# A change to a kernel

A Trainium2 kernel in raw Bass. Each change is traced through the code before it is run; then its result is given, and at the end why.

## The inputs

From the reference program:

~~~python
kernel_name = 'mk_gnn_resnorm_d2_gnn_r8_10e588'
~~~

The reference program's inputs, by name, type and shape:

~~~text
x: float32 [2500, 256]
src: int32 [82500]
dst: int32 [82500]
edge_type_8: int32 [82500]
edge_weight1: float32 [82500, 1]
L0_gnn_basis: float32 [2, 8, 256, 256]
L0_gnn_coeff: float32 [2, 8, 8]
L0_gnn_bias: float32 [2, 256]
L1_gnn_W_in: float32 [256, 256]
L1_gnn_b_in: float32 [256]
L1_gnn_W_agg: float32 [3, 256, 256]
L1_gnn_W_self: float32 [3, 256, 256]
L1_gnn_b_hid: float32 [3, 256]
L1_gnn_W_out: float32 [256, 256]
L1_gnn_b_out: float32 [256]
~~~

## The kernel

This version passes the check below. Parts that the changes do not touch are left out, as marked.

~~~python
from contextlib import ExitStack
import concourse.bass as bass
from concourse import mybir
F32 = mybir.dt.float32
BF16 = mybir.dt.bfloat16
F32R = mybir.dt.float32r
U8 = mybir.dt.uint8
F16 = mybir.dt.float16
I32 = mybir.dt.int32
ALU = mybir.AluOpType
ACT = mybir.ActivationFunctionType
AX = mybir.AxisListType.X
N = 2500
# ... lines 14 to 16 left out
T = 645
LASTP = E - (T - 1) * 128
TA = 3
NA = 215
SW = 10
TW = SW * TA
NW = 22
ZC = 144
NB = 320
NS = 8 * NB
JB = 20
PB = 125
CH = 500
NC = 5
NG = 16
# ... lines 32 to 34 left out
NR = 8
EARLY = 8
# ... lines 37 to 43 stand in the diff
def edge_rows(t):
    return 128 if t < T - 1 else LASTP
def apply_plan():
    plan = ({}, {})
# ... lines 48 to 55 stand in the diff
    plan, a = {}, 0
    for n in range(2 * T):
        while a < T and n >= 90 + a * 1.5 and not T - 10 <= n < T:
            plan.setdefault(n, []).append(a)
# ... lines 60 to 64 left out
    assert a == T
    return plan
def chores_by(t):
# ... lines 68 to 75 stand in the diff
def program(nc, x, ramp, ramp_col, srcT, dstT, etT, wT, large, small, basis, coeff, bias, W_in, b_in, W_agg, W_self,
            b_rows, W_out, b_out, out):
# ... lines 78 to 81 left out
    Ad = dram("Ad", (N + 16, NS), U8)
# ... lines 83 to 85 left out
    with ExitStack() as ctx:
        def sb(n, s, d):
            return ctx.enter_context(nc.sbuf_tensor(n, s, d))
        def sem(name):
            return ctx.enter_context(nc.semaphore(name))
        size = {F32: 4, I32: 4, BF16: 2, F16: 2, U8: 1}
        def lay(reg, *items):
            off, got = 0, []
            for shape, dt in items:
                n = 1
                for s in shape:
                    n *= s
                nb = (n * size[dt] + 31) // 32 * 32
                assert off + nb <= reg.shape[1] * 4, (shape, off + nb)
                v = reg[:, off // 4:(off + nb) // 4]
                v = (v if dt == F32 else v.bitcast(dt))[:, 0:n]
                if len(shape) == 2:
                    v = v.rearrange("p (a b) -> p a b", b=shape[1])
                elif len(shape) == 3:
                    v = v.rearrange("p (a b c) -> p a b c", b=shape[1], c=shape[2])
                got.append(v)
                off += nb
            return got
        wts = sb("wts", [128, 8, 2, 256], F32)
        idn = sb("idn", [128, 128], F32)
        onef = sb("onef", [128, 128], F32)
# ... lines 112 to 119 left out
        bT = sb("bT", [128, 8], F32)
# ... lines 121 to 129 left out
        bai = sb("bai", [128, NW], I32)
        pd1 = sb("pd1", [128, NW], F32)
# ... lines 132 to 134 left out
        off = sb("off", [128, NA], I32)
        chk = sb("chk", [128, 16], F32)
        flag = sb("flag", [128, 1], I32)
        st = sb("st", [128, 4, 6], F32)
# ... lines 139 to 164 stand in the diff
        s_iota, s_prep, s_idn, s_zero, s_chk, s_red, s_flag = (
            sem("s_" + n) for n in ("iota", "prep", "idn", "zero", "chk", "red", "flag"))
        s_land = [sem(f"s_land{i}") for i in range(NG)]
        s_sel, s_sum = sem("s_sel"), sem("s_sum")
        s_za = sem("s_za")
        s_clear, s_carry1, s_prod, s_pg = sem("s_clear"), sem("s_carry1"), sem("s_prod"), sem("s_pg")
        s_hw, s_h1w, s_h1 = sem("s_hw"), sem("s_h1w"), sem("s_h1")
        s_xw = [sem("s_xw0"), sem("s_xw1")]
        s_res, s_bn, s_std, s_rec, s_x1, s_x1d = (sem("s_" + n) for n in ("res", "bn", "std", "rec", "x1", "x1d"))
# ... lines 174 to 180 stand in the diff
        s_x1b = [sem(f"s_x1b{i}") for i in range(4)]
        s_bias, s_out, s_y = sem("s_bias"), sem("s_outp"), sem("s_y")
        s_o, s_od = sem("s_o"), [sem(f"s_od{i}") for i in range(4)]
        (k_start, k_own, k_ix, k_rows, k_prod, k_z, k_x, k_tr, k_ht, k_mm, k_cp, k_row, k_st, k_back, k_y, k_bn, k_sq, k_gather, k_xd, k_md) = (
            sem("k_" + n) for n in ("start", "own", "ix", "rows", "prod", "z", "x", "tr", "ht", "mm", "cp", "row", "st", "back",
# ... lines 186 to 267 left out
        def row_base(e, ap, top):
            return e.value_load(ap, min_val=0, max_val=top)
        def dve_bases(e):
            e.tensor_copy(bai[:, :], ba[:, :]).then_inc(s_prep, 1)
            e.tensor_copy(off[:, :], offf).then_inc(s_prep, 1)
            e.tensor_scalar(ba2i[:, :], ba2[:, :], 8.0, None, ALU.mult).then_inc(s_prep, 1)
            e.tensor_scalar(pd1[:, 1:NW], pd1[:, 1:NW], -1.0, ip[:, 0:1], ALU.mult, ALU.add).then_inc(s_prep, 1)
# ... lines 275 to 280 stand in the diff
                    e.wait_ge(s_sum, n - NG + 1)
# ... lines 282 to 287 stand in the diff
                pair, rest = divmod(i_, 16)
                b, q = divmod(rest, 2)
# ... lines 290 to 318 left out
        def dve_counts(e, a):
            for u in range(0 if a == 0 else a + 2, min(T, a + 3)):
# ... lines 321 to 324 left out
                if u % TA == 0 and u > 0:
                    w = u // TA
# ... lines 327 to 337 stand in the diff
                if g == 0:
                    e.wait_ge(s_wts, 192)
                if g > 1:
                    e.wait_ge(s_h1w, g - 1)
                e.wait_ge(s_pg, gg + 1)
                e.tensor_tensor(hw[:, s, :], Pg[:, s, :], b1[:, :], ALU.add).then_inc(s_hw, 1)
            if l == 1 and k == 9:
                if g < 2:
                    e.wait_ge(s_h1w, NW)
                else:
                    e.wait_ge(s_x1, g - 1)
                e.wait_ge(s_pg, gg + 1)
                e.tensor_tensor(hw[:, s, :], Pg[:, s, :], b2[:, :], ALU.add).then_inc(s_hw, 1)
                e.wait_ge(s_xw[s], 16 * (g // 2 + 1))
                e.wait_ge(s_hw, gg + 1)
                e.tensor_tensor(hw[:, s, :], hw[:, s, :], xw[:, s, :], ALU.add).then_inc(s_res, 1)
                e.wait_ge(s_res, g + 1)
                e.bn_stats(st[:, s, :], hw[:, s, :]).then_inc(s_bn, 1)
                e.wait_ge(s_bn, 2 * g + 1)
                e.bn_aggr(sm[:, s, 0:2], st[:, s, :]).then_inc(s_bn, 1)
            if l == 1 and k == 10:
                e.wait_ge(s_std, g + 1)
                e.reciprocal(sm[:, s, 3:4], sm[:, s, 2:3]).then_inc(s_rec, 1)
                if g < 2:
                    e.wait_ge(s_h1, 16 * NW)
                else:
                    e.wait_ge(s_x1d, 16 * (g - 1))
# ... lines 365 to 370 stand in the diff
                e.wait_ge(s_prod, gg - 1)
            e.tensor_scalar(Ew[:, s, :], iot[:, :], pd1[:, g:g + 1], None, ALU.is_equal).then_inc(s_carry1, 1)
        def dve_add(e, l, w):
            g, wi = divmod(w, SW)
            wg = l * NA + w
            r = row_base(e, off[0:1, w:w + 1], 127)
            o = ZA[:, g % 2, :, bass.ds(r, 16)]
            if wi == 0:
                e.wait_ge(s_clear, 4 * (l * NW + g + 1))
            else:
                e.wait_ge(s_za, wg)
            e.wait_ge(s_sum, l * T + min(T, TA * w + TA))
            e.tensor_tensor(o, o, bank[2 + wg % 4][:, 0:256].rearrange("p (q c) -> p q c", c=16), ALU.add).then_inc(s_za, 1)
        def dve_layer(e, l):
            for t in range(T + (TAIL if l == 0 else 2)):
                n = l * T + t
                for u in range(0 if t == 0 else t + AHEAD - 1, min(T, t + AHEAD)):
                    v = l * T + u
                    if v >= NSS:
                        e.wait_ge(s_sum, v - NSS + 1)
# ... lines 391 to 402 left out
                        dve_weight(e, i)
# ... lines 404 to 411 stand in the diff
                e.wait_ge(s_bas0, 32)
            if m_ >= 8:
                e.wait_ge(s_w1p, m_ - 7)
            e.activation(diag[m_ % 8], idn[:, :], ACT.Copy, scale=cf[:, m_:m_ + 1]).then_inc(s_diag, 1)
# ... lines 416 to 428 left out
        def act_counts(e, a):
            w, i = divmod(a, TA)
            if i < TA - 1:
                return
            if w >= 4:
# ... lines 434 to 441 stand in the diff
                if gg > 1:
                    e.wait_ge(s_hw, gg - 1)
                e.wait_ge(s_prod, gg + 1)
                e.copy(Pg[:, s, :], bank[0][:, 0:256]).then_inc(s_pg, 1)
            if l == 0 and k == 9:
                if g > 1:
                    e.wait_ge(s_h1, 16 * (g - 1))
                e.wait_ge(s_hw, gg + 1)
                e.activation(h1w[:, s, :], hw[:, s, :], ACT.Relu).then_inc(s_h1w, 1)
            if l == 1 and k == 9:
                e.wait_ge(s_bn, 2 * g + 2)
                e.activation(sm[:, s, 2:3], sm[:, s, 1:2], ACT.Sqrt, bias=eps[:, 0:1]).then_inc(s_std, 1)
            if l == 1 and k == 11:
# ... lines 455 to 472 stand in the diff
                if t == 0:
# ... lines 474 to 479 left out
                for g, k in STEPS[l].get(t, []):
                    act_post(e, l, g, k)
                if l == 0 and t < 8 * WPE:
                    act_weight(e, t)
# ... lines 484 to 497 stand in the diff
            e.matmul(bank[6 + r % 2][:, :], diag[n % 8], bas0[:, b, :, :].rearrange("p k o -> p (k o)"), start=(b == 0),
                     stop=(b == 7)).then_inc(s_w1p, 1)
        def pe_counts(e, a):
            w, i = divmod(a, TA)
# ... lines 502 to 512 left out
        def pe_apply(e, l, g, k):
            W = (W1, W2)[l]
# ... lines 515 to 524 left out
            for q in range(2 * k, 2 * k + 2):
                c, r = divmod(q, 8)
                mm = e.matmul(bank[0][:, 0:256], ZA[:, s, q, 0:128], W[:, c, r * 256:(r + 1) * 256], start=(q == 0),
                              stop=(g == 0 and q == 15))
            if k == 7:
                if g > 0:
                    e.wait_ge(s_carry1, l * (NW - 1) + g)
# ... lines 532 to 543 stand in the diff
                mm.then_inc(s_x1t, 1)
            if k == 12:
                e.wait_ge(s_xT, g + 1)
                for mo in range(2):
                    for c in range(2):
# ... lines 549 to 554 stand in the diff
                return
            if wg > 3:
                e.wait_ge(s_za, wg - 3)
            e.wait_ge(s_sel, l * T + t + 1)
            for c in range(2):
                for i in range(TA):
                    n, k = l * T + t - TA + 1 + i, edge_rows(t - TA + 1 + i)
                    if c == 0:
                        e.wait_ge(s_land[n % NG], 16 * (n // NG + 1))
                    mm = e.matmul(bank[2 + wg % 4][:, c * 128:(c + 1) * 128], G[0:k, n % NG, c * 128:(c + 1) * 128],
                                  S[0:k, n % NSS, :], start=(i == 0), stop=(i == TA - 1))
                    if c == 1:
                        mm.then_inc(s_sum, 1)
        def pe_layer(e, l):
            for t in range(T + (TAIL if l == 0 else 2)):
# ... lines 570 to 572 left out
                for g, k in STEPS[l].get(t, []):
                    if k < 8:
                        pe_apply(e, l, g, k)
                    elif l == 1:
                        pe_post(e, g, k)
                if l == 0 and t < 8 * WPE:
                    pe_weight(e, t)
# ... lines 580 to 585 stand in the diff
                e.wait_ge(s_stored, 16 * g)
            e.dma_start(dst[bass.ds(r, 128), :], src_).then_inc(s_stored, 16)
# ... lines 588 to 603 left out
        def sp_layer(e, l):
            for t in range(T + (TAIL if l == 0 else 2)):
                n = l * T + t
                for g, k in STEPS[l].get(t, []):
                    if l == 0 and k == 9:
                        e.wait_ge(s_h1w, g + 1)
                        sp_store(e, H1, g, h1w[:, g % 2, :], s_h1)
                    if l == 1 and k == 10:
                        sp_post(e, g)
# ... lines 613 to 737 stand in the diff
                                ALU.mult).then_inc(s_mean, 1)
            e.wait_ge(s_self, i + 1)
            for mo in range(2):
# ... lines 741 to 757 stand in the diff
        def dve_bias(e, j):
            e.wait_ge(s_x1b[j % 4], 16 * (j // 4 + 1))
# ... lines 760 to 770 stand in the diff
            mm.then_inc(s_out, 1)
# ... lines 772 to 801 left out
        def out_at(l, c, j):
            i = j - 8
# ... lines 804 to 824 stand in the diff
                        if begun is not None:
                            pe_output(e, begun)
                        pe_aggregate(e, l, c, j)
            for j in range(JB - 4, JB):
# ... lines 829 to 856 stand in the diff
                    for n in converts(l, c, JB):
                        convert(e, n, True)
            act_combine(e, 2, NC - 1)
            for j in range(JB - 4, JB):
# ... lines 861 to 884 stand in the diff
                        begun, ended = out_at(l, c, j)
                        if begun is not None:
# ... lines 887 to 899 left out
                    dve_output_end(e, j - 1)
# ... lines 901 to 907 stand in the diff
                    sp_load_x1(e, j + 4)
# ... lines 909 to 911 left out
        (vW2, vG, vS, acc, vy, vz, vh, vh2, wone, brow, dw, vone, ix, base, vrow, vdf, vsf, vt, idx) = lay(
            RY, ((2, 2048), F32), ((256,), F32), ((128,), F32), ((257,), F32), ((256,), F32), ((256,), F32),
            ((2, 128), F32), ((2, 128), F32), ((T,), F32), ((4 * D,), F32), ((2,), F32), ((1,), F32), ((1,), I32),
            ((1,), F32), ((2048,), F32), ((T,), F32), ((T,), F32), ((T,), F32), ((T,), I32))
# ... lines 916 to 947 left out
        def pe_turned(e, src_):
            for k in range(2):
                mm = e.transpose(bank[2][:, k * 128:k * 128 + PB], src_[0:PB, k * 128:(k + 1) * 128], idn[0:PB, 0:PB])
# ... lines 951 to 954 left out
        def pe_product(e, pairs, cols, done):
            last = 2 * len(pairs) - 1
            for i, (h_, w_) in enumerate(pairs):
                for k in range(2):
                    mm = e.matmul(bank[3][0:PB, 0:cols], h_[:, k, 0:PB], w_[:, k, :], start=(i + k == 0), stop=(2 * i + k == last))
# ... lines 960 to 1233 left out
~~~

## The check

Each version is built for the chip and then run in the instruction-level simulator with its race detector on. The run must end, and the outputs must be finite and agree with the reference within bounds. A version can fail by a data race, a semaphore race, a deadlock, NaN or inf, wrong values, a read of memory that it has not written, or a refusal by the build. The simulator fills memory that was never written with NaN and refuses most reads of bytes that still belong to an earlier tile.

## Change 1, to the kernel above

~~~diff
--- before.py
+++ after.py
@@ -37,7 +37,8 @@
 SELF = 5
 FIRST = 16
 WPE = 2
-DG = 100
+NP = 4
+NV = 6
 EPS = 1e-5
 NCH = 123
 TAIL = 12
@@ -48,8 +49,10 @@
     for l in range(2):
         for g in range(NW):
             end = min(TW * g + TW, T) - 1
+            if l == 1 and g == NW - 1:
+                continue
             first, by = (41, 1) if l == 0 and g == 0 else (end + 4, 2) if g < NW - 2 else (end + 3, 1)
-            for k in range(10 if l == 0 else 13):
+            for k in range(10 if l == 0 else 14):
                 plan[l].setdefault(first + by * k, []).append((g, k))
     return plan
 def adjacency_plan():
@@ -68,8 +71,35 @@
     return min(NCH, sum(1 + (u % 3 == 0) if u < 40 else 1 - u % 2 for u in range(t + 1)))
 STEPS = apply_plan()
 COUNTS = adjacency_plan()
-A_LOADS = [n for n in range(1069, 2 * T) if n % 3 == 0][:JB]
-D_SUMS = [n for n in range(1140, 2 * T - 14) if n % 5 == 0][:N // DG]
+GROUPS = [(2 * i, 2 * i + 1) for i in range(9)] + [(18,), (19,), (20, 21)]
+LASTG = len(GROUPS) - 1
+NU = 2 * NC * LASTG
+HALVES = 6
+D_LOAD, D_ADD, D_SUM = ({first + by * j: j for j in range(n)} for first, by, n in ((418, 6, JB), (422, 6, JB), (540, 4, NC)))
+A_LOAD = {min(TW * g + 20, T - 1): g for g in range(NW)}
+def unit_plan():
+    plan = {}
+    for gi in range(LASTG):
+        first, by = (92 + 60 * gi, 6) if gi < 8 else (572, 3) if gi == 8 else (602, 2) if gi == 9 else (631, 1)
+        for u in range(2 * NC):
+            plan.setdefault(first + by * u, []).append((gi, u // 2, u % 2))
+    return plan
+UNITS = unit_plan()
+LAST_CV = [(0, 0), (1, 0), (2, 0), (0, 1), (1, 1), (2, 1), (3, 0), (3, 1), (4, 0), (4, 1)]
+def block_of(gi, c, i):
+    if gi < 9:
+        return 10 * gi + 2 * c + i
+    if gi < LASTG:
+        return 90 + NC * (gi - 9) + c
+    return 100 + LAST_CV.index((c, i))
+def unit_of(gi, c, mo):
+    return 2 * NC * gi + 2 * c + mo
+BLOCKS = {block_of(gi, c, i): (gi, c, i) for gi in range(LASTG + 1) for c in range(NC) for i in range(len(GROUPS[gi]))}
+BLOCKS_AT = {}
+for t_, us in UNITS.items():
+    for gi_, c_, mo_ in us:
+        if mo_ == 0:
+            BLOCKS_AT.setdefault(t_ - 4, []).extend(block_of(gi_, c_, i_) for i_ in range(len(GROUPS[gi_])))
 def take(e, sem, v=1):
     e.wait_ge(sem, v)
     e.sem_clear(sem)
@@ -139,26 +169,35 @@
         sm = sb("sm", [128, 4, 4], F32)
         rdeg = sb("rdeg", [128, N], F32)
         hT = sb("hT", [128, 2, N], F32)
-        RX = sb("RX", [128, 12800], F32)
+        mask = sb("mask", [128, NW], F32)
+        df, sf, aq, offf, rowf = lay(hT[:, :, :].rearrange("p k n -> p (k n)"), *[((T,), F32)] * 3, ((NA,), F32), ((NB,), F32))
+        with ExitStack() as inner:
+            RX = inner.enter_context(nc.sbuf_tensor("RX", [128, 13808], F32))
+            RY = inner.enter_context(nc.sbuf_tensor("RY", [128, 20480], F32))
         bas0, bas1, W1 = lay(RX, ((8, 2, 256), F32), ((8, 2, 256), F32), ((2, 2048), F32))
         bas = [bas0, bas1]
-        A_sb = lay(RX, ((JB, N), U8))[0]
-        df, sf, aq, offf, rowf = lay(hT[:, :, :].rearrange("p k n -> p (k n)"), *[((T,), F32)] * 3, ((NA,), F32), ((NB,), F32))
-        with ExitStack() as inner:
-            RY = inner.enter_context(nc.sbuf_tensor("RY", [128, 20480], F32))
-        (Mr, Nr, Aw8, Mp, G, S, W2, ZA, Ew, Pg, hw, h1w, xw, xT) = lay(
+        (Mr, Nr, Aw8, Mp, G, S, W2, ZA, Ew, Pg, hw, h1w, xw, xT, hwn) = lay(
             RY, ((NSL, 128), BF16), ((NSL, NB), BF16), ((4, NB), U8), ((4, 128), BF16), ((NG, 256), F32),
             ((NSS, 128), F32), ((2, 2048), F32), ((2, 16 * ZC), F32), ((2, 128), F32), ((2, 256), F32),
-            ((2, 256), F32), ((2, 256), F32), ((2, 256), F32), ((2, 256), F32))
+            ((2, 256), F32), ((2, 256), F32), ((2, 256), F32), ((2, 256), F32), ((2, 256), F32))
         ZA = ZA.rearrange("p s (q c) -> p s q c", c=ZC)
         diag = [v[:, k, h * 128:(h + 1) * 128] for v in (xw, xT) for k in range(2) for h in range(2)]
+        with ExitStack() as inner:
+            sagg = inner.enter_context(nc.sbuf_tensor("sagg", [128, 2, N], F32))
+            D8 = inner.enter_context(nc.sbuf_tensor("D8", [128, 2, N + 12], U8))
+            A8 = inner.enter_context(nc.sbuf_tensor("A8", [128, NP, N + 4], U8))
+            ArP = inner.enter_context(nc.sbuf_tensor("ArP", [128, NV, CH], F32R))
+            hsP = inner.enter_context(nc.sbuf_tensor("hsP", [128, NP, 2, 256], F32R))
+        AhS = sb("AhS", [128, NC * 2 - HALVES, JB // 2, CH], U8)
+        AhG = sb("AhG", [128, HALVES, JB // 2, CH], U8)
+        sb("pad", [128, 1308], F32)
+        Ah = [AhG[0:PB, h, :, :] for h in range(HALVES)] + [AhS[0:PB, h, :, :] for h in range(2 * NC - HALVES)]
         Ar = sb("Ar", [128, NR, CH], F32R)
         hs = sb("hs", [128, JB, 2, 256], F32R)
         agT = sb("agT", [128, 2, 2, CH], F32)
         yb = sb("yb", [128, 4, 256], F32)
         ob = sb("ob", [128, 4, 256], F32)
         x1b = sb("x1b", [128, 4, 256], F32)
-        assert EARLY * 512 + NR * CH <= 8512
         bank = [ctx.enter_context(nc.psum_tensor(f"bank{i}", [128, 512], F32)) for i in range(8)]
         s_src, s_dst, s_et, s_wgt, s_base, s_bas0, s_bas1, s_wts = (
             sem("s_" + n) for n in ("src", "dst", "et", "wgt", "base", "bas0", "bas1", "wts"))
@@ -174,7 +213,12 @@
         s_x1t, s_xT, s_win, s_put = (sem("s_" + n) for n in ("x1t", "xT", "win", "put"))
         s_chore, s_diag, s_w1p, s_w1c = (sem("s_" + n) for n in ("chore", "diag", "w1p", "w1c"))
         s_hot, s_cnt, s_aw8, s_ad = (sem("s_" + n) for n in ("hot", "cnt", "aw8", "ad"))
-        s_A, s_deg, s_dsum, s_dmax, s_rdeg = (sem("s_" + n) for n in ("A", "deg", "dsum", "dmax", "rdeg"))
+        s_d8, s_dacc, s_dsum, s_dmax, s_rdeg = ([sem("s_d8_0"), sem("s_d8_1")], sem("s_dacc"), sem("s_dsum"), sem("s_dmax"), sem("s_rdeg"))
+        s_a8 = [sem(f"s_a8_{i}") for i in range(NP)]
+        s_mask, s_cv, s_hwin, s_nself, s_hi0, s_lo0 = (sem("s_" + n) for n in ("mask", "cv", "hwin", "nself", "hi0", "lo0"))
+        s_part, s_acc, s_half, s_scl, s_withself, s_fin, s_sumf = (
+            sem("s_" + n) for n in ("part", "acc", "half", "scl", "withself", "fin", "sumf"))
+        s_ah = [sem(f"s_ah{h}") for h in range(2 * NC)]
         s_node, s_hi, s_lo = sem("s_node"), sem("s_hi"), sem("s_lo")
         s_arA, s_arD, s_agg, s_mean, s_self, s_sum2, s_relu = (
             sem("s_" + n) for n in ("arA", "arD", "agg", "mean", "self", "sum2", "relu"))
@@ -275,6 +319,8 @@
             e.tensor_scalar(pd2[:, 1:NA], pd2[:, 1:NA], -8.0, None, ALU.mult).then_inc(s_prep, 1)
             e.memset(onef[:, :], 1.0).then_inc(s_prep, 1)
             e.wait_ge(s_prep, 40)
+            e.tensor_scalar(mask[:, 0:NW - 1], pd1[:, 1:NW], 0.0, None, ALU.is_lt).then_inc(s_mask, 1)
+            e.memset(mask[:, NW - 1:NW], 1.0).then_inc(s_mask, 1)
         def pool_fast(e):
             for n in range(FIRST, 2 * T):
                 if n >= NG:
@@ -282,6 +328,18 @@
                 if n == T:
                     e.wait_ge(s_h1, 16 * NW)
                 rows_of(e, n, x if n < T else H1)
+            for u in range(2 * NC):
+                c, mo = divmod(u, 2)
+                e.wait_ge(s_put, 2 * NW if c == NC - 1 else 2 * (NW - 3))
+                e.wait_ge(s_scl, u + 1)
+                o = sagg[:, mo, c * CH:(c + 1) * CH]
+                e.tensor_tensor(o, o, hT[:, mo, c * CH:(c + 1) * CH], ALU.add).then_inc(s_withself, 1)
+            for u in range(2 * NC):
+                c, mo = divmod(u, 2)
+                o = agT[:, c % 2, mo, :]
+                e.wait_ge(s_withself, u + 1)
+                e.wait_ge(s_fin, u + 1)
+                e.tensor_tensor(o, o, sagg[:, mo, c * CH:(c + 1) * CH], ALU.add).then_inc(s_sumf, 1)
         def dve_weight(e, i):
             if i < 48 or i >= 59:
                 l, i_, W, r0 = (0, i, W1, WPE) if i < 48 else (1, i - 59, W2, 0)
@@ -327,11 +385,46 @@
                     e.tensor_scalar(Mp[:, w % 4, :], iotN[:, 0:128], pd2[:, w:w + 1], None, ALU.is_equal)
                 e.tensor_scalar(Mr[:, u % NSL, :], iotN[:, 0:128], c1[:, u:u + 1], None, ALU.is_equal)
                 e.tensor_scalar(Nr[:, u % NSL, :], iotN[:, :], bcol[:, u:u + 1], None, ALU.is_equal).then_inc(s_hot, 1)
-        def dve_degree(e, d):
-            if d == 0:
-                e.wait_ge(s_A, 16 * JB)
-            a = A_sb[0:PB, :, d * DG:(d + 1) * DG].rearrange("p j n -> p n j")
-            e.tensor_reduce(rdeg[0:PB, d * DG:(d + 1) * DG], a, AX, ALU.add).then_inc(s_deg, 1)
+        def dve_degree(e, j):
+            e.wait_ge(s_d8[j % 2], 16 * (j // 2 + 1))
+            if j == 0:
+                e.tensor_copy(rdeg[0:PB, :], D8[0:PB, 0, 0:N]).then_inc(s_dacc, 1)
+            else:
+                e.wait_ge(s_dacc, j)
+                e.tensor_tensor(rdeg[0:PB, :], D8[0:PB, j % 2, 0:N], rdeg[0:PB, :], ALU.add).then_inc(s_dacc, 1)
+        def dve_reciprocal(e, c):
+            rc = rdeg[:, c * CH:(c + 1) * CH]
+            e.wait_ge(s_dsum, c + 1)
+            e.tensor_scalar(rc, bank[6 + c % 2][:, 0:CH], 1.0, None, ALU.max).then_inc(s_dmax, 1)
+            e.wait_ge(s_dmax, c + 1)
+            e.reciprocal(rc, rc).then_inc(s_rdeg, 1)
+        def dve_low(e, g):
+            if g >= NP:
+                e.wait_ge(s_part, 2 * NC * (last_group(g - NP) + 1))
+            e.wait_ge(s_put, 2 * g + 2)
+            e.scalar_tensor_tensor(hsP[:, g % NP, 1, :], bank[1][:, 0:256], mask[:, g:g + 1], hsP[:, g % NP, 0, :].bitcast(F32),
+                                   ALU.mult, ALU.subtract).then_inc(s_lo0, 1)
+        def dve_unit(e, gi, c, mo):
+            q, o = unit_of(gi, c, mo), sagg[:, mo, c * CH:(c + 1) * CH]
+            e.wait_ge(s_part, q + 1)
+            if gi == 0:
+                e.tensor_copy(o, unit_bank(q)[:, 0:CH]).then_inc(s_acc, 1)
+            else:
+                e.wait_ge(s_acc, q - 2 * NC + 1)
+                e.tensor_tensor(o, unit_bank(q)[:, 0:CH], o, ALU.add).then_inc(s_acc, 1)
+        def dve_scale(e, u):
+            c, mo = divmod(u, 2)
+            if u == 0:
+                e.wait_ge(s_rdeg, NC)
+            e.wait_ge(s_acc, NU - 2 * NC + u + 1)
+            o = sagg[:, mo, c * CH:(c + 1) * CH]
+            e.tensor_tensor(o, o, rdeg[:, c * CH:(c + 1) * CH], ALU.mult).then_inc(s_scl, 1)
+        def dve_final(e, u):
+            c, mo = divmod(u, 2)
+            if u >= 4:
+                e.wait_ge(s_relu, u - 3)
+            e.wait_ge(s_part, NU + u + 1)
+            e.tensor_tensor(agT[:, c % 2, mo, :], final_bank(u)[:, 0:CH], rdeg[:, c * CH:(c + 1) * CH], ALU.mult).then_inc(s_fin, 1)
         def dve_post(e, l, g, k):
             s, gg = g % 2, l * NW + g
             if l == 0 and k == 9:
@@ -365,6 +458,8 @@
                     e.wait_ge(s_x1t, g - 1)
                 e.wait_ge(s_rec, g + 1)
                 e.tensor_scalar(h1w[:, s, :], hw[:, s, :], sm[:, s, 0:1], sm[:, s, 3:4], ALU.subtract, ALU.mult).then_inc(s_x1, 1)
+            if l == 1 and k == 13:
+                dve_low(e, g)
         def dve_carry1(e, l, g):
             s, gg = g % 2, l * NW + g
             if gg > 2:
@@ -404,8 +499,13 @@
                 if t < T:
                     for a in COUNTS.get(n, []):
                         dve_counts(e, a)
-                    if n in D_SUMS:
-                        dve_degree(e, D_SUMS.index(n))
+                if l == 1:
+                    for gi, c, mo in UNITS.get(t - 1, []):
+                        dve_unit(e, gi, c, mo)
+                    if t in D_ADD:
+                        dve_degree(e, D_ADD[t])
+                    if t - 2 in D_SUM:
+                        dve_reciprocal(e, D_SUM[t - 2])
         def act_diag(e, m_):
             if m_ == 0:
                 e.wait_ge(s_idn, 1)
@@ -434,8 +534,25 @@
                 e.wait_ge(s_ad, 16 * (w - 3))
             e.wait_ge(s_cnt, a + 1)
             e.copy(Aw8[:, w % 4, :], bank[6 + w % 2][:, 0:NB]).then_inc(s_aw8, 1)
-        def post_bank(g):
-            return bank[1] if g < NW - 1 else bank[4]
+        def last_group(g):
+            return [i for i, ws in enumerate(GROUPS) if g in ws][0]
+        def unit_bank(q):
+            return bank[5 if q < 2 * NC * 9 else 5 + q % 2]
+        def final_bank(u):
+            return bank[2 + u if u < HALVES else u - 4]
+        def act_block(e, n):
+            gi, c, i = BLOCKS[n]
+            g = GROUPS[gi][i]
+            e.wait_ge(s_a8[g % NP], 16 * (g // NP + 1))
+            if n >= 106:
+                if n < 109:
+                    e.wait_ge(s_half, 2 * (n - 105))
+                else:
+                    e.wait_ge(s_part, NU + 2)
+            elif n >= NV:
+                gp, cp, ip_ = BLOCKS[n - NV]
+                e.wait_ge(s_part, unit_of(gp, cp, 1) + 1)
+            e.copy(ArP[:, n % NV, :], A8[:, g % NP, c * CH:(c + 1) * CH]).then_inc(s_cv, 1)
         def act_post(e, l, g, k):
             s, gg = g % 2, l * NW + g
             if k == 7:
@@ -455,18 +572,24 @@
                 if g > 1:
                     e.wait_ge(s_win, g - 1)
                 e.wait_ge(s_x1t, g + 1)
-                e.copy(xT[:, s, :], post_bank(g)[:, 0:256]).then_inc(s_xT, 1)
+                e.copy(xT[:, s, :], bank[1][:, 0:256]).then_inc(s_xT, 1)
             if l == 1 and k == 12:
+                if g > 1:
+                    e.wait_ge(s_nself, g - 1)
+                e.wait_ge(s_win, g + 1)
+                e.activation(hwn[:, s, 0:128], bank[1][:, 256:384], ACT.Identity, bias=bT[:, 0:1])
+                e.activation(hwn[:, s, 128:256], bank[1][:, 384:512], ACT.Identity, bias=bT[:, 1:2]).then_inc(s_hwin, 1)
+            if l == 1 and k == 13:
                 if g == 0:
-                    e.wait_ge(s_chore, 58)
+                    e.wait_ge(s_mask, 2)
+                    e.wait_ge(s_chore, NCH)
+                if g >= NP:
+                    e.wait_ge(s_part, 2 * NC * (last_group(g - NP) + 1))
                 r = row_base(e, bai[0:1, g:g + 1], N - 128)
-                for mo in range(2):
-                    if g > 0 and mo == 0:
-                        e.wait_ge(s_put, 2 * g)
-                    if mo == 0:
-                        e.wait_ge(s_win, g + 1)
-                    e.activation(hT[:, mo, bass.ds(r, 128)], post_bank(g)[:, 256 + 128 * mo:384 + 128 * mo], ACT.Identity,
-                                 bias=bT[:, mo:mo + 1]).then_inc(s_put, 1)
+                e.wait_ge(s_nself, g + 1)
+                e.activation(hsP[:, g % NP, 0, :], bank[1][:, 0:256], ACT.Copy, scale=mask[:, g:g + 1]).then_inc(s_hi0, 1)
+                e.activation(hT[:, 0, bass.ds(r, 128)], bank[1][:, 256:384], ACT.Identity, bias=bT[:, 2:3]).then_inc(s_put, 1)
+                e.activation(hT[:, 1, bass.ds(r, 128)], bank[1][:, 384:512], ACT.Identity, bias=bT[:, 3:4]).then_inc(s_put, 1)
         def act_layer(e, l):
             for t in range(T + (TAIL if l == 0 else 2)):
                 n = l * T + t
@@ -484,14 +607,9 @@
                 if t < T:
                     for a in COUNTS.get(n, []):
                         act_counts(e, a)
-                    if n in A_LOADS:
-                        j = A_LOADS.index(n)
-                        if j == 0:
-                            e.wait_ge(s_ad, 16 * NA)
-                            e.wait_ge(s_chore, NCH)
-                            e.wait_ge(s_w1p, 8 * WPE)
-                            e.wait_ge(s_prod, NW)
-                        e.dma_start(A_sb[0:PB, j, :], Ad[j * PB:(j + 1) * PB, 0:N]).then_inc(s_A, 16)
+                if l == 1:
+                    for b in BLOCKS_AT.get(t, []):
+                        act_block(e, b)
         def pe_weight(e, n):
             r, b = divmod(n, 8)
             e.wait_ge(s_diag, n + 1)
@@ -532,12 +650,11 @@
                     mm = e.matmul(bank[0][:, 0:256], Ew[:, s, :], Pg[:, 1 - s, :], start=False, stop=True)
                 mm.then_inc(s_prod, 1)
         def pe_post(e, g, k):
-            s, tb = g % 2, post_bank(g)
+            s, tb = g % 2, bank[1]
             if k == 11:
-                if g == NW - 1:
-                    e.wait_ge(s_za, 2 * NA)
-                elif g > 0:
+                if g > 0:
                     e.wait_ge(s_put, 2 * g)
+                    e.wait_ge(s_lo0, g)
                 e.wait_ge(s_x1, g + 1)
                 for c in range(2):
                     mm = e.transpose(tb[:, c * 128:(c + 1) * 128], h1w[:, s, c * 128:(c + 1) * 128], idn[:, :])
@@ -549,6 +666,67 @@
                         mm = e.matmul(tb[:, 256 + 128 * mo:384 + 128 * mo], wts[:, 0, c, mo * 128:(mo + 1) * 128],
                                       xT[:, s, c * 128:(c + 1) * 128], start=(c == 0), stop=(c == 1))
                 mm.then_inc(s_win, 1)
+            if k == 13:
+                e.wait_ge(s_hwin, g + 1)
+                for c in range(2):
+                    e.matmul(tb[:, 0:256], hwn[:, s, c * 128:(c + 1) * 128], wts[:, 1, c, :], start=(c == 0), stop=(c == 1))
+                for mo in range(2):
+                    for c in range(2):
+                        mm = e.matmul(tb[:, 256 + 128 * mo:384 + 128 * mo], wts[:, 2, c, mo * 128:(mo + 1) * 128],
+                                      hwn[:, s, c * 128:(c + 1) * 128], start=(c == 0), stop=(c == 1))
+                mm.then_inc(s_nself, 1)
+        def pe_unit(e, gi, c, mo):
+            q, ws = unit_of(gi, c, mo), GROUPS[gi]
+            if q > 2 * NC * 9 + 1:
+                e.wait_ge(s_acc, q - 1)
+            elif q == 2 * NC * 9 + 1:
+                e.wait_ge(s_dmax, NC)
+            elif q > 0:
+                e.wait_ge(s_acc, q)
+            if q == 0:
+                e.wait_ge(s_pg, NW + 1)
+            if c + mo == 0:
+                e.wait_ge(s_lo0, ws[-1] + 1)
+            for i, g in enumerate(ws):
+                n = block_of(gi, c, i)
+                e.wait_ge(s_cv, n + 1)
+                for part in range(2):
+                    mm = e.matmul(unit_bank(q)[:, 0:CH], hsP[:, g % NP, part, mo * 128:(mo + 1) * 128], ArP[:, n % NV, :],
+                                  start=(i + part == 0), stop=(i == len(ws) - 1 and part == 1))
+            mm.then_inc(s_part, 1)
+        def pe_half(e, u):
+            c, mo = divmod(u, 2)
+            g, n = GROUPS[LASTG][0], block_of(LASTG, c, 0)
+            if u == 0:
+                e.wait_ge(s_acc, NU)
+                e.wait_ge(s_za, 2 * NA)
+                e.wait_ge(s_dmax, NC)
+                e.wait_ge(s_lo0, g + 1)
+            e.wait_ge(s_cv, n + 1)
+            for part in range(2):
+                mm = e.matmul(final_bank(u)[:, 0:CH], hsP[:, g % NP, part, mo * 128:(mo + 1) * 128], ArP[:, n % NV, :],
+                              start=(part == 0), stop=False)
+            mm.then_inc(s_half, 1)
+        def pe_final(e, u):
+            c, mo = divmod(u, 2)
+            if u == 0:
+                e.wait_ge(s_lo0, NW)
+            if u >= HALVES:
+                e.wait_ge(s_fin, u - HALVES + 1)
+            for i in range(0 if u >= HALVES else 1, 2):
+                g, n = GROUPS[LASTG][i], block_of(LASTG, c, i)
+                e.wait_ge(s_cv, n + 1)
+                for part in range(2):
+                    mm = e.matmul(final_bank(u)[:, 0:CH], hsP[:, g % NP, part, mo * 128:(mo + 1) * 128], ArP[:, n % NV, :],
+                                  start=(i + part == 0), stop=(i + part == 2))
+            mm.then_inc(s_part, 1)
+        def pe_degree(e, c):
+            if c == 0:
+                e.wait_ge(s_dacc, JB)
+                e.wait_ge(s_aw8, NA)
+            if c > 1:
+                e.wait_ge(s_dmax, c - 1)
+            e.matmul(bank[6 + c % 2][:, 0:CH], onef[0:PB, :], rdeg[0:PB, c * CH:(c + 1) * CH], start=True, stop=True).then_inc(s_dsum, 1)
         def pe_sums_of(e, l, t):
             wg = l * NA + t // TA
             if t % TA < TA - 1:
@@ -580,6 +758,11 @@
                 if t < T:
                     for a in COUNTS.get(n, []):
                         pe_counts(e, a)
+                if l == 1:
+                    for gi, c, mo in UNITS.get(t, []):
+                        pe_unit(e, gi, c, mo)
+                    if t in D_SUM:
+                        pe_degree(e, D_SUM[t])
         def sp_store(e, dst, g, src_, s_stored):
             r = row_base(e, bai[0:1, g:g + 1], N - 128)
             if g > 0:
@@ -613,125 +796,126 @@
                 if t < T:
                     for a in COUNTS.get(n, []):
                         sp_counts(e, a)
+                if l == 1:
+                    if t in A_LOAD:
+                        sp_load_rows(e, A_LOAD[t])
+                    if t in D_LOAD:
+                        sp_load_degrees(e, D_LOAD[t])
+                    if t == 600:
+                        e.wait_ge(s_dacc, JB)
+                        sp_load_half(e, 0)
+        def sp_load_rows(e, g):
+            r = row_base(e, bai[0:1, g:g + 1], N - 128)
+            if g == 0:
+                e.wait_ge(s_prod, NW)
+                e.wait_ge(s_chore, NCH)
+                e.wait_ge(s_w1p, 8 * WPE)
+            if g >= NP:
+                gp = last_group(g - NP)
+                e.wait_ge(s_cv, block_of(gp, NC - 1, len(GROUPS[gp]) - 1) + 1)
+            e.wait_ge(s_ad, 16 * min(NA, SW * (g + 1)))
+            e.dma_start(A8[:, g % NP, 0:N], Ad[bass.ds(r, 128), 0:N]).then_inc(s_a8[g % NP], 16)
+        def sp_load_degrees(e, j):
+            if j == 0:
+                e.wait_ge(s_ad, 16 * NA)
+            if j > 1:
+                e.wait_ge(s_dacc, j - 1)
+            e.dma_start(D8[0:PB, j % 2, 0:N], Ad[j * PB:(j + 1) * PB, 0:N]).then_inc(s_d8[j % 2], 16)
+        def sp_load_half(e, h):
+            c, first = h // 2, h % 2 * (JB // 2)
+            e.dma_start(Ah[h], Ad[first * PB:(first + JB // 2) * PB, c * CH:(c + 1) * CH].rearrange("(j p) n -> p j n", p=PB)).then_inc(
+                s_ah[h], 16)
         def sp_post(e, g):
             e.wait_ge(s_x1, g + 1)
             sp_store(e, X1, g, h1w[:, g % 2, :], s_x1d)
             if g + 2 < NW:
                 sp_load_x(e, g + 2)
         def converted(n):
-            if n < NC * JB:
+            if n < JB:
                 return s_arA, n + 1
             if n % 2:
-                return s_arA, NC * JB + (n - NC * JB + 1) // 2
-            return s_arD, (n - NC * JB) // 2 + 1
+                return s_arA, JB + (n - JB + 1) // 2
+            return s_arD, (n - JB) // 2 + 1
         def convert(e, n, on_act):
             l, q = divmod(n, NC * JB)
             c, j = divmod(q, JB)
-            if (l == 0 or n % 2 == 1) != on_act:
+            if (n < JB or n % 2 == 1) != on_act:
                 return
             if n >= NR:
                 e.wait_ge(s_agg, n - NR + 1)
-            i_, o = A_sb[0:PB, j, c * CH:(c + 1) * CH], Ar[0:PB, n % NR, :]
+            h = 2 * c + j // (JB // 2)
+            e.wait_ge(s_ah[h], 16)
+            i_, o = Ah[h][:, j % (JB // 2), :], Ar[0:PB, n % NR, :]
             if on_act:
                 e.copy(o, i_).then_inc(s_arA, 1)
             else:
                 e.tensor_copy(o, i_).then_inc(s_arD, 1)
         def converts(l, c, j):
-            n = (l * NC + c) * JB + j
-            return range(max(NR, n + 6), min(3 * NC * JB, n + 7)) if j else range(0)
+            n = ((l - 1) * NC + c) * JB + j
+            return range(max(NR, n + 6), min(2 * NC * JB, n + 7)) if j else range(0)
         def blocks_at(l, c, j):
-            if l == 0 and c == 0:
-                return [(0, j + 3)] if EARLY - 3 <= j < JB - 3 else []
+            if l == 1 and c == 0:
+                return [(1, j + 3)] if EARLY - 3 <= j < JB - 3 else []
             if c == 0:
                 return [(l, JB - 4 + (j - 4) // 2)] if j in (4, 6, 8, 10) else []
             return [(l + 1, j - 2)] if l < 2 and c == NC - 1 and 2 <= j < JB - 2 else []
         def pe_node(e, l, j):
-            i, b = l * JB + j, bank[6 + j % 2]
-            if l == 0:
-                e.wait_ge(s_put, 2 * NW if j >= 4 * (NC - 1) else 2 * (NW - 1))
-                if j < 2:
-                    e.wait_ge(s_aw8, NA)
-                else:
-                    e.wait_ge(s_lo, i - 1)
+            i, b = (l - 1) * JB + j, bank[6 + j % 2]
+            e.wait_ge(s_relu, 2 * ((l - 1) * NC + j // 4 + 1))
+            if i < 2:
+                e.wait_ge(s_fin, HALVES)
             else:
-                e.wait_ge(s_relu, 2 * ((l - 1) * NC + j // 4 + 1))
-                if l == 1 and j < 2:
-                    e.wait_ge(s_dmax, NC)
-                else:
-                    e.wait_ge(s_lo, i - 1)
+                e.wait_ge(s_lo, i - 1)
             for k in range(2):
                 mm = e.matmul(b[0:PB, 0:256], hT[:, k, j * PB:(j + 1) * PB], wts[:, 1 + 2 * l, k, :], start=(k == 0), stop=(k == 1))
             mm.then_inc(s_node, 1)
         def act_node(e, l, j):
-            if l > 0:
-                e.wait_ge(s_agg, (l * NC - 1) * JB + j + 1)
-            elif j == EARLY:
+            if l > 1:
+                e.wait_ge(s_agg, ((l - 1) * NC - 1) * JB + j + 1)
+            elif j == 0:
                 e.wait_ge(s_prod, 2 * NW)
-            e.wait_ge(s_node, l * JB + j + 1)
+            e.wait_ge(s_node, (l - 1) * JB + j + 1)
             e.copy(hs[0:PB, j, 0, :], bank[6 + j % 2][0:PB, 0:256]).then_inc(s_hi, 1)
         def dve_node(e, l, j):
-            if l == 0 and j == EARLY:
-                e.wait_ge(s_prod, 2 * NW)
-            e.wait_ge(s_hi, l * JB + j + 1)
+            e.wait_ge(s_hi, (l - 1) * JB + j + 1)
             e.tensor_tensor(hs[0:PB, j, 1, :], bank[6 + j % 2][0:PB, 0:256], hs[0:PB, j, 0, :].bitcast(F32),
                             ALU.subtract).then_inc(s_lo, 1)
-        def pe_degree(e, c):
-            rc = rdeg[:, c * CH:(c + 1) * CH]
-            if c == 0:
-                e.wait_ge(s_deg, N // DG)
-                e.wait_ge(s_lo, JB)
-            else:
-                e.wait_ge(s_dmax, c)
-            e.matmul(bank[6][:, 0:CH], onef[0:PB, :], rc[0:PB, :], start=True, stop=True).then_inc(s_dsum, 1)
-        def dve_reciprocal(e, c):
-            rc = rdeg[:, c * CH:(c + 1) * CH]
-            e.wait_ge(s_dsum, c + 1)
-            e.tensor_scalar(rc, bank[6][:, 0:CH], 1.0, None, ALU.max).then_inc(s_dmax, 1)
-            e.wait_ge(s_dmax, c + 1)
-            e.reciprocal(rc, rc).then_inc(s_rdeg, 1)
-        def degree_at(l, c, j):
-            if l > 0:
-                return None
-            return 0 if c == 0 and j == 18 else c if c > 0 and j == 1 else None
         def pe_aggregate(e, l, c, j):
-            n, i = (l * NC + c) * JB + j, l * NC + c
+            i = (l - 1) * NC + c
+            n = i * JB + j
             bs = (2 * (i % 2), 2 * (i % 2) + 1)
             if j == 0:
                 if i == 0:
                     e.wait_ge(s_pg, 2 * NW)
-                    e.wait_ge(s_put, 2 * (NW - 1))
+                    e.wait_ge(s_put, 2 * NW)
+                    e.wait_ge(s_lo0, NW)
                 elif i == 1:
-                    e.wait_ge(s_za, 2 * NA)
+                    e.wait_ge(s_fin, 2 * NC)
                 else:
                     e.wait_ge(s_mean, 2 * (i - 1))
             e.wait_ge(*converted(n))
-            e.wait_ge(s_lo, l * JB + j + 1)
+            e.wait_ge(s_lo, (l - 1) * JB + j + 1)
             for mo in range(2):
                 for q in range(2):
                     mm = e.matmul(bank[bs[mo]][:, 0:CH], hs[0:PB, j, q, mo * 128:(mo + 1) * 128], Ar[0:PB, n % NR, :],
                                   start=(j == 0 and q == 0), stop=(j == JB - 1 and q == 1))
             mm.then_inc(s_agg, 1)
         def pe_self(e, l, c):
-            i = l * NC + c
+            i = (l - 1) * NC + c
             if i == 0:
-                e.wait_ge(s_za, 2 * NA)
+                e.wait_ge(s_fin, 2 * NC)
             else:
                 e.wait_ge(s_sum2, 2 * i)
-            if l == 0:
-                e.wait_ge(s_put, 2 * NW)
-            else:
-                e.wait_ge(s_relu, 2 * ((l - 1) * NC + c + 1))
+            e.wait_ge(s_relu, 2 * (i + 1))
             for mo in range(2):
                 for k in range(2):
                     mm = e.matmul(bank[4 + mo][:, 0:CH], wts[:, 2 + 2 * l, k, mo * 128:(mo + 1) * 128],
                                   hT[:, k, c * CH:(c + 1) * CH], start=(k == 0), stop=(k == 1))
             mm.then_inc(s_self, 1)
         def dve_mean(e, l, c):
-            i, s = l * NC + c, (l * NC + c) % 2
-            if i > 1:
-                e.wait_ge(s_relu, 2 * (i - 1))
-            if l == 0:
-                e.wait_ge(s_rdeg, c + 1)
+            i = (l - 1) * NC + c
+            s = i % 2
+            e.wait_ge(s_relu, 2 * (NC + max(0, i - 1)))
             e.wait_ge(s_agg, (i + 1) * JB)
             for mo in range(2):
                 e.tensor_tensor(agT[:, s, mo, :], bank[2 * s + mo][:, 0:CH], rdeg[:, c * CH:(c + 1) * CH],
@@ -741,17 +925,19 @@
                 e.wait_ge(s_mean, 2 * i + mo + 1)
                 e.tensor_tensor(agT[:, s, mo, :], bank[4 + mo][:, 0:CH], agT[:, s, mo, :], ALU.add).then_inc(s_sum2, 1)
         def act_combine(e, l, c):
-            i, s = l * NC + c, (l * NC + c) % 2
+            i = (l - 1) * NC + c
+            s = i % 2
             for mo in range(2):
                 e.wait_ge(s_sum2, 2 * i + mo + 1)
                 e.activation(hT[:, mo, c * CH:(c + 1) * CH], agT[:, s, mo, :], ACT.Relu,
                              bias=bT[:, 2 + 2 * l + mo:3 + 2 * l + mo]).then_inc(s_relu, 1)
         def out_bank(j):
-            return bank[(6, 7, 2, 3)[j % 4] if j >= JB - 4 else 6 + j % 2]
+            return bank[(6, 7, 0, 1)[j % 4] if j >= JB - 4 else 6 + j % 2]
         def sp_load_x1(e, j):
             if j == 0:
                 e.wait_ge(s_x1d, 16 * NW)
                 e.wait_ge(s_win, NW)
+                e.wait_ge(s_nself, NW)
             if j >= 4:
                 e.wait_ge(s_y, j - 3)
             e.dma_start(x1b[0:PB, j % 4, :], X1[j * PB:(j + 1) * PB, :]).then_inc(s_x1b[j % 4], 16)
@@ -760,11 +946,11 @@
             e.tensor_tensor(x1b[0:PB, j % 4, :], x1b[0:PB, j % 4, :], bo[0:PB, :], ALU.add).then_inc(s_bias, 1)
         def pe_output(e, j):
             if j < 2:
-                e.wait_ge(s_lo, 3 * JB)
+                e.wait_ge(s_lo, 2 * JB)
             elif j < JB - 2:
                 e.wait_ge(s_y, j - 1)
             else:
-                e.wait_ge(s_mean, 2 * (2 * NC + 4))
+                e.wait_ge(s_mean, 2 * (NC + 4))
             e.wait_ge(s_relu, 2 * (2 * NC + j // 4 + 1))
             for k in range(2):
                 mm = e.matmul(out_bank(j)[0:PB, 0:256], hT[:, k, j * PB:(j + 1) * PB], wts[:, 7, k, :], start=(k == 0), stop=(k == 1))
@@ -804,21 +990,27 @@
             if l < 2 or c == 0 or i < 0:
                 return None, None
             return (4 * (c - 1) + i // 3 if i % 3 == 0 and i < 12 else None), (4 * (c - 1) + i // 3 if i % 3 == 2 else None)
+        def act_relu(e, u):
+            c, mo = divmod(u, 2)
+            e.wait_ge(s_sumf, u + 1)
+            e.activation(hT[:, mo, c * CH:(c + 1) * CH], agT[:, c % 2, mo, :], ACT.Relu).then_inc(s_relu, 1)
         def pe_mean_layers(e):
             last = NW - 1
             for k in range(8):
                 pe_apply(e, 1, last, k)
+            for u in range(HALVES):
+                pe_half(e, u)
+            for k in (11, 12, 13):
+                pe_post(e, last, k)
+            for u in range(2 * NC):
+                pe_final(e, u)
             for j in range(EARLY):
-                pe_node(e, 0, j)
-            for l in range(3):
+                pe_node(e, 1, j)
+            for l in (1, 2):
                 for c in range(NC):
                     for j in range(JB):
                         for m, i in blocks_at(l, c, j):
                             pe_node(e, m, i)
-                        if l == 0 and c == 0 and j in (2, 4):
-                            pe_post(e, last, 11 if j == 2 else 12)
-                        if degree_at(l, c, j) is not None:
-                            pe_degree(e, c)
                         if j == SELF:
                             pe_self(e, l, c)
                         begun, _ = out_at(l, c, j)
@@ -829,28 +1021,39 @@
                 pe_output(e, j)
         def act_mean_layers(e):
             last = NW - 1
+            for n in range(100, 106):
+                act_block(e, n)
+            act_post(e, 1, last, 7)
+            act_block(e, 106)
+            act_block(e, 107)
+            act_post(e, 1, last, 9)
+            act_block(e, 108)
             e.wait_ge(s_sum, 2 * T)
             e.wait_ge(s_ad, 16 * NA)
-            e.wait_ge(s_A, 16 * JB)
-            for n in range(NR):
+            for n in range(2):
                 convert(e, n, True)
-            act_post(e, 1, last, 7)
-            for j in range(4):
-                act_node(e, 0, j)
-            act_post(e, 1, last, 9)
+            act_post(e, 1, last, 11)
+            act_post(e, 1, last, 12)
+            act_post(e, 1, last, 13)
+            act_block(e, 109)
+            for n in range(2, NR):
+                convert(e, n, True)
+            for u in range(6):
+                act_relu(e, u)
+            for u in range(6, 2 * NC):
+                act_node(e, 1, u - 6)
+                act_relu(e, u)
             for j in range(4, EARLY):
-                act_node(e, 0, j)
-            for l in range(3):
+                act_node(e, 1, j)
+            for l in (1, 2):
                 for c in range(NC):
                     for j in range(JB):
                         for n in converts(l, c, j):
                             convert(e, n, True)
-                        if l + c > 0 and j == 2:
+                        if (l > 1 or c > 0) and j == 2:
                             act_combine(e, l if c else l - 1, c - 1 if c else NC - 1)
                         for m, i in blocks_at(l, c, j):
                             act_node(e, m, i)
-                        if l == 0 and c == 0 and j in (2, 4):
-                            act_post(e, 1, last, 11 if j == 2 else 12)
                         begun, _ = out_at(l, c, j)
                         if begun is not None:
                             act_output(e, begun)
@@ -861,24 +1064,31 @@
                 act_output(e, j)
         def dve_mean_layers(e):
             last = NW - 1
-            e.wait_ge(s_sum, 2 * T)
-            e.wait_ge(s_ad, 16 * NA)
             dve_carry1(e, 1, last)
-            for j in range(4):
-                dve_node(e, 0, j)
+            for u in range(5):
+                dve_scale(e, u)
             dve_post(e, 1, last, 9)
-            for j in range(4, EARLY):
-                dve_node(e, 0, j)
+            for u in range(5, 8):
+                dve_scale(e, u)
             dve_post(e, 1, last, 10)
-            for l in range(3):
+            for u in range(8, 2 * NC):
+                dve_scale(e, u)
+            dve_post(e, 1, last, 13)
+            e.wait_ge(s_prod, 2 * NW)
+            for u in range(8):
+                dve_final(e, u)
+            for u in range(8, 2 * NC):
+                dve_node(e, 1, u - 8)
+                dve_final(e, u)
+            for j in range(2, EARLY):
+                dve_node(e, 1, j)
+            for l in (1, 2):
                 for c in range(NC):
                     for j in range(JB):
                         for n in converts(l, c, j):
                             convert(e, n, False)
                         for m, i in blocks_at(l, c, j):
                             dve_node(e, m, i)
-                        if degree_at(l, c, j) is not None:
-                            dve_reciprocal(e, c)
                         if l == 2 and c == 1 and j == 3:
                             dve_bias(e, 0)
                             dve_bias(e, 1)
@@ -901,7 +1111,18 @@
             dve_output_end(e, JB - 1)
         def sp_mean_layers(e):
             sp_post(e, NW - 1)
-            for j in range(4):
+            e.wait_ge(s_cv, 110)
+            for h in (1, 2):
+                sp_load_half(e, h)
+            for j in range(2):
+                sp_load_x1(e, j)
+            e.wait_ge(s_part, NU + 2 * NC)
+            for h in range(3, HALVES):
+                sp_load_half(e, h)
+            e.wait_ge(s_sumf, 2 * NC)
+            for h in range(HALVES, 2 * NC):
+                sp_load_half(e, h)
+            for j in range(2, 4):
                 sp_load_x1(e, j)
             for j in range(JB):
                 if j + 4 < JB:
~~~

### Trace

1. Hunks in order.
- Constants: `DG` goes; `NP = 4` and `NV = 6` come.
- Plans: `apply_plan` gains k = 13 and drops the last layer-1 group. `GROUPS`, `UNITS`, `BLOCKS`, `A_LOAD`, `D_LOAD`, `D_ADD`, `D_SUM` are new.
- SBUF: `RX` grows from 12800 to 13808 words and shares a scoped stack with `RY` (20480). `lay(RY, ...)` gains `hwn`. overlays are `sagg, D8, A8, ArP, hsP`, then `AhS, AhG, pad`, ahead of the unchanged `Ar, hs, agT, yb, ob, x1b`. The assert `EARLY * 512 + NR * CH <= 8512` goes.
- Semaphores: `s_A` and `s_deg` go; `s_d8`, `s_a8`, `s_ah`, `s_part`, `s_acc` and others come.
- Pool: the self-term adds into `sagg` and `agT`.
- DVE: row-wise degree, low parts, units, scale, final.
- ACT: blocks, `hwn`, k = 13.
- PE: units on banks 5 and 6, halves and finals on banks 2 to 7 and 0 to 5, `pe_degree` on banks 6 and 7.
- SP: loads of `A8`, `D8`, `Ah`.
- Mean layers: l = 0 is folded into the units, and indices shift by one layer.

2. Overlay of `RX`, in words. `sagg` 0 to 5000; `D8` is 2*2512 B = 1256 words, to 6256; `A8` is 4*2504 B = 2504 words, to 8760; `ArP` 3000, to 11760; `hsP` 2048, to 13808. That is exactly the end of `RX`, so the second stack stays clear of `RY`. The first lay needs 3*4096 = 12288, which fits.

3. Third overlay. `AhS` is 4*5000 B = 5000 words. `AhG` is 30000 B = 7500 words, to 12500, and `pad` of 1308 ends at 13808. Padding each tensor to 32 B would move `Ar` by at most a few words. Does half 0, loaded at t = 600, hit live `A8`? It covers 5000 to 6250, inside `D8`, and `e.wait_ge(s_dacc, JB)` closes it. Halves 1 and 2 cover 6250 to 8750, over `A8`, after `s_cv` 110, the last block (n = 109) read. Halves 3 to 5 cover `ArP` and `hsP`, after `s_part >= NU + 2 * NC`. Halves 6 to 9 replace `sagg` after `s_sumf >= 10`.

4. Reused `RX` bytes. `sp_load_rows` for g = 0 waits `s_prod >= NW`, `s_chore` and `s_w1p >= 16` before writing where bas and W1 were. `act_post` k = 13 writes `hsP` over the tail of W1; ACT has already waited on layer-1 products through k = 7, and it waits `s_chore >= NCH`. Closed.

5. Unit banks. q = 0 and 1 use bank 5, and q = 1 waits `s_acc >= 1`. For the alternating part, q = 90 uses bank 5 and waits `s_acc >= 90`. q = 91 uses bank 6 and waits `s_dmax >= 5`, which ends the degree readers. q = 92 waits `s_acc >= 91`. The `dve_unit` adds take one PSUM input and one SBUF input, which is legal. Closed.

6. `dve_low`: PSUM `bank[1]`, scalar `mask`, SBUF `hsP`. One PSUM tensor, legal. `s_put >= 2 * g + 2` follows ACT's read of bank 1, so the two engines do not meet in that bank. PE's next transpose waits `s_put >= 2 * g` and `s_lo0 >= g`. Closed.

7. Space in `RY` after adding `hwn`. By the `lay` arguments, with NSL and NSS among the omitted constants:
- `Mr` plus `Nr`: NSL*(256 + 640) = 896*NSL bytes
- `Aw8`: 4*320 = 1280
- `Mp`: 4*128*2 = 1024
- `G`: 16*256*4 = 16384
- `S`: 512*NSS
- `W2`: 16384
- `ZA`: 2*16*144*4 = 18432
- `Ew`: 1024
- `Pg, hw, h1w, xw, xT`: 5*2048 = 10240
- `hwn`: 2048

From `W2` on this is 48128 bytes, or 12032 words, with `hwn`. `RY` has 81920 bytes, so `W2` may start no later than byte 33792, word 8448.

8. Where does `W2` start? The removed assert bounds the early part of the later overlay: `Ar` (4000 words) plus `EARLY` = 8 nodes of `hs` (4096 words) is 8096, against 8512. In the passing code the first eight nodes were written before `s_prod >= 2 * NW`, while `W2` was still being read; j = `EARLY` was the first node to wait for it. The bound is therefore meant as the word offset of `W2`. 8512 words are 34048 bytes; less 18688 for `Aw8`, `Mp` and `G` leaves 15360. NSL = 8 and NSS = 16 give 7168 + 8192 = 15360 exactly. So the printed bound agrees with round ring depths to the byte.

9. With `W2` at 8512, in words: `W2` ends at 12608, `ZA` at 17216, `Ew` at 17472, `Pg` at 17984, `hw` at 18496, `h1w` at 19008, `xw` at 19520, `xT` at 20032. The passing code had 448 words spare. `hwn`, `((2, 256), F32)`, needs 512 and ends at 20544, beyond 20480. In bytes, off + nb = 80128 + 2048 = 82176 against `reg.shape[1] * 4` = 81920. The line `assert off + nb <= reg.shape[1] * 4` would fire by 256 bytes. Every size involved is a multiple of 32, so rounding does not alter it. The constants themselves are left out, so this rests on the reading in step 8.

10. Remaining places. `agT` lies at 14240 to 16240 of `RY`, over `ZA`; `dve_final` follows `e.wait_ge(s_prod, 2 * NW)`, so the reader of `ZA` is done. `x1b` lies at 18288 to 19312, over `hw`, `h1w` and part of `xw`. `sp_load_x1` waits `s_x1d` 16*22, `s_win` and `s_nself`. That closes `h1w` and `hw`, since `s_x1` precedes them. Early finals: u = 6 takes bank 2 after `s_fin >= 1`, when u = 0 has been read out. ACT block 109 waits `s_part >= NU + 2`; n = 109 reuses slot 1 of block 103, (c = 1, i = 1), which the u = 2 and 3 finals read.

11. That last item needs the order in `LAST_CV`. Index 3 is (0, 1), so 103 is c = 0, i = 1, read by finals u = 0 and 1. `s_part >= NU + 2` covers both. Corrected and closed. Blocks 106 to 108 reuse 100 to 102, the c = 0, 1, 2 first halves, and wait `s_half` 2, 4, 6. Closed.

12. Weighing. The synchronisation examined holds. The one place that does not add up is the unchanged `RY` size under the new `hwn`: 512 words into a remaining 448, met while the kernel is being built, before any instruction runs. It is certain if the omitted ring depths agree with the removed 8512 bound. If the rings are smaller, the risky accesses are the overlays of step 3, closed by `s_dacc`, `s_cv` 110, `s_part` and `s_sumf`. The forecast is a build stop at the `lay` assert.

Verdict before the run: the build refuses it (chance of passing: 36 in 100).

### Result

The version failed with a data race.

~~~text
PsumBankConflict: PSUM bank conflict (core 0): PE WRITE(bank5) and the earlier DVE READ(bank5) both use PSUM bank 5, partitions 0-31, and nothing orders them: the earlier instruction is DVE instruction #2235 and engine PE is only synchronized with DVE instructions through #2234.
Prior Instruction I-21010 : DVE TensorCopy wait:S[s_part]>=1 out=[dt.float32@sagg_set:[[5000, 128], [1, 500]]] in=[dt.float32@bank5_set:[[512, 128], [1, 500]]]  update:S[s_acc]++1
Current Instruction I-4500 :  PE Matmult wait:S[s_land5]>=752 out=[dt.float32@bank5_set:[[512, 128], [1, 128]]] in=[dt.float32@RY_set+7104:[[20480, 128], [1, 128]], dt.float32@RY_set+3648:[[20480, 128], [1, 128]]] start_tensor_calc=True stop_tensor_calc=False tile_size=(128, 128) tile_position=(0, 0) 
~~~

## Trying a fix

The message names two uses of bank 5. The DVE read is `dve_unit` for q = 0, waiting `s_part` >= 1 and raising `s_acc`. The PE write waits `s_land5` >= 752 = 16 * 47, so n = 46 * 16 + 5 = 741: layer 1, t = 96, window 32, wg = 247, and `bank[2 + wg % 4]` is bank 5. Its guard `s_za` >= wg - 3 counts window adds, never unit reads. The change's `unit_bank` set this off: step 5 compared units only with units and degrees. Banks 0 and 1 serve apply and post, and 6 and 7 the counts while units begin, so layer-1 sums must give up bank 5. A ring of banks 2 to 4 needs matching PE and DVE choices and the guard wg - 2.

~~~diff
--- before.py
+++ after.py
@@ -476,5 +476,5 @@
                 e.wait_ge(s_za, wg)
             e.wait_ge(s_sum, l * T + min(T, TA * w + TA))
-            e.tensor_tensor(o, o, bank[2 + wg % 4][:, 0:256].rearrange("p (q c) -> p q c", c=16), ALU.add).then_inc(s_za, 1)
+            e.tensor_tensor(o, o, sum_bank(wg)[:, 0:256].rearrange("p (q c) -> p q c", c=16), ALU.add).then_inc(s_za, 1)
         def dve_layer(e, l):
             for t in range(T + (TAIL if l == 0 else 2)):
@@ -537,4 +537,6 @@
         def last_group(g):
             return [i for i, ws in enumerate(GROUPS) if g in ws][0]
+        def sum_bank(wg):
+            return bank[2 + wg % 4 if wg < NA else 2 + (wg - NA) % 3]
         def unit_bank(q):
             return bank[5 if q < 2 * NC * 9 else 5 + q % 2]
@@ -733,5 +735,5 @@
                 return
             if wg > 3:
-                e.wait_ge(s_za, wg - 3)
+                e.wait_ge(s_za, wg - 3 if l == 0 else wg - 2)
             e.wait_ge(s_sel, l * T + t + 1)
             for c in range(2):
@@ -740,5 +742,5 @@
                     if c == 0:
                         e.wait_ge(s_land[n % NG], 16 * (n // NG + 1))
-                    mm = e.matmul(bank[2 + wg % 4][:, c * 128:(c + 1) * 128], G[0:k, n % NG, c * 128:(c + 1) * 128],
+                    mm = e.matmul(sum_bank(wg)[:, c * 128:(c + 1) * 128], G[0:k, n % NG, c * 128:(c + 1) * 128],
                                   S[0:k, n % NSS, :], start=(i == 0), stop=(i == TA - 1))
                     if c == 1:
~~~

Layer-1 sums leave bank 5 to the units. At the boundary, windows 215, 216 and 217 take banks 2, 3 and 4 from 212, 213 and 214; wg - 2 waits for exactly those adds. Later reuse is three windows apart. The tighter guard could deadlock if a left-out DVE step waits for later PE work, but the two-step layer-1 tail makes that unlikely. No space changes. A second race hidden in the overlays is the larger risk. Chance of passing: 77 in 100.

The patched version passed the check.

The run confirms that the patched version passes the check; it was not run on a chip. The patch cures the fault and gives up one of the four sum slots in layer 1. The hunks were run only together. "layer-1 sums must give up bank 5" is too strong: sums and units could also share it, with sums waiting on `s_acc`, units on `s_za` and the steps reordered so that DVE's add of a window in bank 5 comes before its read of the next unit there, which was not run. The try's t = 96 is the edge tile; `pe_sums_of` issues that matmul at step t = 98, in the same window. The deadlock forecast concerned left-out DVE lines; none appeared.

## Why change 1 failed

The deciding rule is in the Trainium skill's PSUM page: two engines in one bank and quadrant at once raise a collision, and colliding reads return wrong data. A chip would be harmed when they overlap (not run). Unordered sums could also overwrite the unit's product before DVE reads it. Before the change no units used bank 5, and its sum slots were guarded by `s_za`.

The trace in hindsight. Step 5 closed bank 5 too early, and step 12's statement that the synchronisation holds falls with it. Step 1 also misplaced the finals: `final_bank` gives banks 2 to 7 for u below 6 and banks 2 to 5 after that, never bank 0 or 1.

Steps 8 and 9 took the removed 8512 bound for W2's exact start and chose NSS = 16 to fit. Step 8 is also wrong about the passing code: there `act_post(e, 1, last, 7)` waits for `s_prod` >= 44 = 2 * NW before the first `act_node`, so the first eight nodes were written after the last read of `W2`. The build did not refuse, as step 12 forecast. The message's operands at 3648 and 7104 put `G` at 2368 and `S` at 6464, so NSL = 8. `S` is in slot 5 as well, so 741 % NSS is 5, and the passed `lay` assert keeps NSS below 16, so NSS is 8. W2 then starts at word 7488 and `hwn` ends at 19520, within the 20480 words of `RY`, so nothing overflows. Step 9's addresses from `W2` on are therefore wrong, and so is what step 10 says `x1b` covers, though its addresses for `agT` and `x1b` hold, up to the few words of padding that step 3 allows. `agT` also runs into `Ew`, whose last read the same wait on `s_prod` covers, and `x1b` lies over part of `xw`, `xT` and part of `hwn`.

To carry over. When a change gives a PSUM bank to a new stream, list every index expression that can reach that bank while the stream is live, the unchanged rotating ones included, and find the semaphore, or chain of semaphores, that orders each two uses by different engines in the same quadrant. A removed bound is no measure of an unseen layout.
